# A change to a kernel

A Trainium2 kernel in raw Bass. Each change is traced through the code before it is run; then its result is given, and at the end why.

## The inputs

The reference program's inputs, by name, type and shape:

~~~text
L0_attn_x: float32 [16, 512, 128]
L0_attn_W_q: float32 [128, 128]
L0_attn_b_q: float32 [128]
L0_attn_W_k: float32 [128, 128]
L0_attn_b_k: float32 [128]
L0_attn_W_v: float32 [128, 128]
L0_attn_b_v: float32 [128]
L0_attn_W_o: float32 [128, 128]
L0_attn_b_o: float32 [128]
L0_attn_rel_k_table: float32 [5, 8]
L0_attn_rel_v_table: float32 [5, 8]
L0_ffn_router_w: float32 [8, 128]
L0_ffn_router_bias: float32 [8]
L0_ffn_sw1: float32 [128, 256]
L0_ffn_sw3: float32 [128, 256]
L0_ffn_sw2: float32 [256, 128]
L0_ffn_ew1: float32 [8, 128, 128]
L0_ffn_ew2: float32 [8, 128, 128]
~~~

## The kernel

This version passes the check below. Parts that the changes do not touch are left out, as marked.

~~~python
from contextlib import ExitStack
import numpy as np
import concourse.bass as bass
from concourse import mybir
F32 = mybir.dt.float32
F16 = mybir.dt.float16
BF16 = mybir.dt.bfloat16
U32 = mybir.dt.uint32
F32R = mybir.dt.float32r
ALU = mybir.AluOpType
ACT = mybir.ActivationFunctionType
AX = mybir.AxisListType
P = 128
NSEQ, SEQ = 16, 512
NT = SEQ // P
H, D = 16, 8
NPAIR, NGRP = H // 2, H // 4
SCALE = float(D) ** -0.5
EPS = 1e-5
M_UNIT = 16.0
MASKED = -1e30
HALF = P // 2
M_ROW = HALF - 1
NE, HR, HS = 8, 128, 256
NC = HS // P
DIAG = P + 1
QT0 = 12
WIDTH = [SEQ - P * kt for kt in range(NT)]
E_UNITS = [[(0, 0, 0)], [(0, 1, 0), (0, 3, 384)], [(0, 2, 0), (1, 2, 256)], [(1, 0, 0)], [(1, 1, 0), (1, 3, 384)]]
S_UNITS = [[(0, 3, 0)], [(0, 2, 0), (0, 0, 384)], [(0, 1, 0), (1, 1, 256)], [(1, 3, 0)], [(1, 2, 0), (1, 0, 384)]]
NU = len(E_UNITS)
ROUNDS = NU * NGRP
# ... lines 33 to 52 stand in the diff
        self.F, self.A, self.B, self.C = self._on(t0).values()
        self.f, self.a, self.b, self.c = t0, t0 - 1, t0 - 2, t0 - 3
    @staticmethod
# ... lines 56 to 59 left out
    def at(self, count, rate):
        return count if self.u is None else self.u * (2 * rate) + count
    def _uses(self, order, what):
        before = sum(self._on(t)[STAGE[w]] for t in range(self.t0) for w in order)
        return before + sum(self._on(self.t0)[STAGE[w]] for w in order[:order.index(what)])
    def misc(self, what):
        return self.at(self._uses(MISC_ORDER, what), len(MISC_ORDER))
    def s_use(self, what):
        n = self._uses(S_RING, what)
        return self.at(n, len(S_RING)), n % RING
    def s_turn(self, what):
        return self.at(self._uses(S_RING, what) // RING, len(S_RING) // RING)
# ... lines 72 to 77 left out
        return self.at(sum(self._on(t)[STAGE[w]] for t in range(self.t0) for w in E_RING), len(E_RING))
# ... lines 79 to 86 left out
    def at(self, extra, rate):
        n = rate * self.s0 + extra
        return n if self.u is None else self.u * (2 * rate) + n
# ... lines 90 to 109 left out
class Own:
# ... lines 111 to 117 left out
        self.st = st
# ... lines 119 to 127 left out
        self.st, self.first = Step(0, f.u), self.n
# ... lines 129 to 131 left out
    def mark(self, ins):
        ins.then_inc(self.sem, 1)
        self.n += 1
    def settle(self, apart=None):
        self.eng.wait_ge(self.sem, self.st.at(self.n, self.per_step))
        if apart is not None:
            self.eng.sem_inc(apart, 1)
def need(eng, sem, value):
    if not isinstance(value, int) or value > 0:
        eng.wait_ge(sem, value)
def wait_apart(eng, sem, value, passed):
    need(eng, sem, value)
    eng.sem_inc(passed, 1)
def block_kernel(nc, x, W_q, b_q, W_k, b_k, W_v, b_v, W_o, b_o, rel_k, rel_v,
                 router_w, router_bias, sw1, sw3, sw2, ew1, ew2, out):
    ctx = ExitStack()
    with ctx:
        def sb(name, shape, dt=F32):
            return ctx.enter_context(nc.sbuf_tensor(name, shape, dt))
        def sem(name):
            return ctx.enter_context(nc.semaphore(name))
# ... lines 153 to 163 left out
        wv = sb("wv", [P, P])
# ... lines 165 to 178 left out
        dv = sb("dv", [P, 2, P])
# ... lines 180 to 192 left out
        with ExitStack() as fronts:
            def sb_front(name, shape, dt=F32):
                return fronts.enter_context(nc.sbuf_tensor(name, shape, dt))
            xn = sb_front("xn", [P, NT, P])
            xnT = sb_front("xnT", [P, 1 + SEQ])
# ... lines 198 to 205 left out
            e1 = sb_front("e1", [P, SEQ])
        gate_rows = sb("gate_rows", [P, NE, SEQ])
        sb("rest_of_fronts", [P, 2 * SEQ + 8])
# ... lines 209 to 228 stand in the diff
        st2 = sb("st2", [P, NT, 6])
        mv2 = sb("mv2", [P, NT, 2])
        var2 = sb("var2", [P, NT])
# ... lines 232 to 238 left out
        xn2T = oT
# ... lines 240 to 248 left out
        with ExitStack() as attention:
            def sb_attention(name, shape, dt=F32):
                return attention.enter_context(nc.sbuf_tensor(name, shape, dt))
# ... lines 252 to 276 left out
        ps_s = [ctx.enter_context(nc.psum_tensor(f"ps_s{i}", [P, SEQ], F32)) for i in range(RING)]
        ps_av = ctx.enter_context(nc.psum_tensor("ps_av", [P, SEQ], F32))
        ps_misc = ctx.enter_context(nc.psum_tensor("ps_misc", [P, SEQ], F32))
        names = """
            attn_loaded qk_loaded x_loaded0 x_loaded1 x_loaded2 const_made const_ready rolled bias_full bias_ready
            m_made masked_made v_rows k_rows q_rows
# ... lines 283 to 289 stand in the diff
            gate_made gateT_full gateT_copied gates_stored front_full act_ready hidden_ready high_ready low_ready
            dve_low second_done fT_ready f_tok_full stats4 rs4_ready z4_ready out_ready stored""".split()
        S = {n: sem(n) for n in names}
        x_loaded = [S["x_loaded0"], S["x_loaded1"], S["x_loaded2"]]
        stacks = [[S[f"stacks{par}{half}"] for half in range(2)] for par in range(2)]
        mrow = [S["mrow0"], S["mrow1"]]
        s_free = [S[f"s_free{i}"] for i in range(RING)]
        gate_in = [sem(f"gate_in{i}") for i in range(NE)]
        front = [ps_e[0], ps_e[1], ps_e[2], ps_s[0]]
# ... lines 299 to 305 stand in the diff
            return v.rearrange("(hf p4 b d) -> b hf d p4", hf=2, b=2, d=D)
        passed = {n: S["passed_" + n] for n in ("sp", "pool", "dve", "pe")}
        block = ctx.enter_context(nc.Block())
        @block.sync
        def _(sp):
            def load(dst, src):
                sp.dma_start(dst, src, allow_slow_non_contiguous=True).then_inc(S["qk_loaded"], 16)
            sp.dma_start(xr[:, 0, :].rearrange("p (i d) -> p i d", i=NT), x_v[:, 0]).then_inc(x_loaded[0], 16)
# ... lines 314 to 319 left out
            sp.dma_start(xr[:, 1, :].rearrange("p (i d) -> p i d", i=NT), x_v[:, 1]).then_inc(x_loaded[1], 16)
            xe_loaded = [S["xe_loaded0"], S["xe_loaded1"]]
            def load_xe(s, par):
                sp.dma_start(xeT[par][:, :], xnT_dram[s]).then_inc(xe_loaded[par], 16)
            def load_gate(s, e):
                rows = gates_dram.rearrange("(s e t) p -> s e (t p)", e=NE, t=NT)[s, e]
                sp.dma_start(gate_rows[:, e, :], rows.partition_broadcast(P)).then_inc(gate_in[e], 16)
            def stacks_out(st, s, half):
                par, prs = s % 2, slice(4 * half, 4 * half + 4)
                if s < 2:
                    sp.wait_ge(S["k_rows"], s + 1)
                    sp.wait_ge(S["q_rows"], s + 1)
                for stk, parts in ((qs[par], (qh, qh, ql, ql)), (ks[par], (kh, kl, kh, kl))):
                    if s == 0 and half == 0 and stk is ks[par]:
                        continue
                    for b in range(2):
                        for r, part in enumerate(parts):
# ... lines 337 to 342 stand in the diff
                    row = HALF * b + M_ROW
                    sp.dma_start(qs[s % 2][row:row + 1, 4 * half:4 * half + 4, :],
                                 mT[half][b:H // 2:2, :]).then_inc(mrow[half], 16)
            def step(st):
                if st.A:
                    need(sp, S["e_full"], st.e_past())
# ... lines 349 to 354 stand in the diff
                                     (w_first[:, 2:4, :], sw3.rearrange("d (c h) -> d c h", c=NC)),
                                     (w_first[:, 4:, :], ew1.rearrange("e d h -> d e h")),
                                     (w_second[:, 0:NC, :], sw2.rearrange("(c p) d -> p c d", p=P)),
                                     (w_second[:, NC:, :], ew2.rearrange("e h d -> h e d"))):
                        sp.dma_start(dst, src).then_inc(S["ffn_loaded"], 16)
                if st.F:
                    wait_apart(sp, S["qk_split"], st.at(2 * (st.f + 1), 2), passed["sp"])
                    if st.B:
                        wait_apart(sp, S["e_full"], st.e_use(f"e{HALF_UNITS - 1}")[0] + 1, passed["sp"])
                    stacks_out(st, st.f, 0)
                if st.t0 == 0:
                    sp.dma_start(xr[:, 2:, :].rearrange("p b (i d) -> p b i d", i=NT),
# ... lines 367 to 369 left out
                if st.t0 == NSEQ + 2:
                    sp.wait_ge(S["gateT_copied"], 2)
# ... lines 372 to 377 left out
                    sp.wait_ge(S["gates_stored"], 32)
                    for e in range(NE):
                        load_gate(0, e)
                    sp.wait_ge(S["av_full"], NGRP * NSEQ)
                    sp.wait_ge(S["xnT_stored"], 16 * (NSEQ - 1))
                    load_xe(0, 0)
                    load_xe(1, 1)
                if st.C:
                    wait_apart(sp, S["misc_free"], st.misc("xn2") + 1, passed["sp"])
                    sp.dma_start(xnT_dram[st.seq(st.c)], xn2T[:, :]).then_inc(S["xnT_stored"], 16)
            steps(sp, step)
            def ffn(f):
                if f.s0 + 2 < NSEQ:
                    wait_apart(sp, S["xe_split"], f.at(1, 1), passed["sp"])
                    load_xe(f.seq(f.s0 + 2), f.s0 % 2)
                for e in range(NE):
                    if f.s0 < NSEQ - 1:
                        wait_apart(sp, S["hidden_ready"], f.at(EXPERT_POS[e] + 1, len(UNITS)), passed["sp"])
                        load_gate(f.seq(f.s0 + 1), e)
                if f.s0 == 1:
                    sp.wait_ge(S["gateT_copied"], 3)
                    sp.dma_start(gates_dram[EARLY * NE * NT:],
                                 gate_sb[0:(NSEQ - EARLY) * NE * NT, 0, :]).then_inc(S["gates_stored"], 16)
                    sp.wait_ge(S["gates_stored"], 48)
                if f.s0 > 0:
                    result_out(f, -1)
            def result_out(f, s):
                wait_apart(sp, S["out_ready"], f.at(s + 1, 1), passed["sp"])
                sp.dma_start(out_v[:, f.seq(f.s0 + s)], result[:, :].rearrange("p (i d) -> p i d", i=NT)).then_inc(
                    S["stored"], 16)
            sp.wait_ge(S["xnT_stored"], 16 * NSEQ)
            ffn_steps(sp, ffn)
            result_out(Ffn(NSEQ - 1), 0)
            sp.wait_ge(S["stored"], 16 * NSEQ)
        @block.gpsimd
        def _(pool):
            def zeros(ins):
                ins.then_inc(S["const_made"], 1)
            zeros(pool.memset(ident[:, :], 0.0))
            zeros(pool.memset(ident16[:, :], 0.0))
            zeros(pool.memset(below[:, :], 1.0))
            zeros(pool.memset(masked_at[:, :], 0.0))
            zeros(pool.memset(head_sel[:, :, :, :], 0.0))
            zeros(pool.memset(neg_half[:, :], -0.5))
            zeros(pool.memset(m_col[:, :], 0.0))
# ... lines 423 to 428 stand in the diff
                                   pattern=[[-1, P]], channel_multiplier=1).then_inc(S["const_ready"], 1)
            pool.affine_select(out=below[:, :], in_=below[:, :], compare_op=ALU.is_ge, fill=0.0, base=0,
                               pattern=[[-1, P]], channel_multiplier=1).then_inc(S["const_ready"], 1)
            for half in range(2):
                v = head_sel[:, :, 4 * half:4 * half + 4, :]
                pool.affine_select(out=v, in_=v, compare_op=ALU.not_equal, fill=1.0, base=-32 * half,
                                   pattern=[[-4, D], [-1, NPAIR // 2], [-64, 2]],
                                   channel_multiplier=1).then_inc(S["const_ready"], 1)
            pool.affine_select(out=m_col[:, :], in_=m_col[:, :], compare_op=ALU.not_equal, fill=-M_UNIT,
                               base=-M_ROW, pattern=[[0, 2]], channel_multiplier=1).then_inc(S["m_made"], 1)
            pool.wait_ge(S["m_made"], 1)
            pool.affine_select(out=m_col[:, :], in_=m_col[:, :], compare_op=ALU.not_equal, fill=-M_UNIT,
# ... lines 441 to 453 left out
            own = Own(pool, S["pool_own"], CHAIN_POOL)
            def normalise(st, seq, dst, src, mv, var, rs, got):
                wait_apart(pool, S[got], st.at(seq + 1, 1), passed["pool"])
# ... lines 457 to 464 left out
            def mask_tiles(st, lo, hi):
                for g, part in ((i // NU, i % NU) for i in range(lo, hi)):
                    last = {0: 3, 1: 3, 2: 5, 3: 9, 4: 9}[part]
                    wait_apart(pool, S["e_done"], st.e_use(f"e{2 * NU * g + last}")[0] + 1, passed["pool"])
# ... lines 469 to 472 left out
                    cols = [[0, 2], [1, P]] if part in (1, 4) else [[0, 4], [1, DIAG]]
                    pool.affine_select(out=v, in_=v, compare_op=ALU.is_ge, fill=0.0, base=-2,
                                       pattern=cols, channel_multiplier=-1).then_inc(S["p_masked"], 1)
            def split(st):
                wait_apart(pool, S["e_done"], st.e_use("k")[0] + 1, passed["pool"])
                pool.tensor_tensor(ql[:, :], qf[:, :], qh[:, :], ALU.subtract).then_inc(S["qk_split"], 1)
                pool.tensor_tensor(kl[:, :], kf[:, :], kh[:, :], ALU.subtract).then_inc(S["qk_split"], 1)
            def near_products(st):
                wait_apart(pool, S["kd_ready"], 2 * st.f + 2, passed["pool"])
                pool.tensor_tensor(e0[:, :], kd[1][:, :], qf[:, :], ALU.mult).then_inc(S["e_ready"], 1)
                pool.tensor_tensor(e1[:, 1:SEQ], kd[0][:, 0:SEQ - 1], qf[:, 1:SEQ], ALU.mult).then_inc(S["e_ready"], 1)
# ... lines 484 to 492 stand in the diff
                    a = v_near[:, n, :, cols].rearrange("p t (h d) -> p t h d", d=D)
                    o = pv_near[:, n, :, cols].rearrange("p t (h d) -> p t h d", d=D)
                    pb = p01[:, n, :, hs].unsqueeze(3).to_broadcast([P, NT, 8, D])
                    own.mark(pool.tensor_tensor(o, a, pb, ALU.mult))
                pool.tensor_tensor(p_near[s % 2][:, :, hs], p01[:, 0, :, hs], p01[:, 1, :, hs],
                                   ALU.add).then_inc(S["near_ready"], 1)
                own.settle()
                pool.tensor_tensor(near[s % 2][:, :, cols], pv_near[:, 0, :, cols], pv_near[:, 1, :, cols],
                                   ALU.add).then_inc(S["near_ready"], 1)
            def step(st):
                own.begin(st)
                def masks(lo, hi):
                    if st.B:
# ... lines 506 to 519 left out
                if st.C:
# ... lines 521 to 523 left out
                    pool.tensor_tensor(xv, xv, y[:, :, :].rearrange("p i d -> p (i d)"),
                                       ALU.add).then_inc(S["x1_ready"], 1)
# ... lines 526 to 568 left out
        def _(act):
# ... lines 570 to 591 left out
            def exp_unit(st, i):
                g, u, b = i // (2 * NU), i % (2 * NU) // 2, i % 2
                n, bank = st.e_use(f"e{i}")
# ... lines 595 to 597 left out
                act.activation(prob[g % 2][:, u, b, :], ps_e[bank][:, :], ACT.Exp,
                               scale=SCALE).then_inc(S["e_done"], 1)
            def xT_out(st):
                n, bank = st.e_use("xT")
                act.wait_ge(S["e_full"], n + 1)
                act.copy(xnT[:, 1:1 + SEQ], ps_e[bank][:, :]).then_inc(S["e_done"], 1)
            def q_out(st):
                n, bank = st.e_use("q")
                act.wait_ge(S["e_full"], n + 1)
                if st.t0 == 0:
                    act.wait_ge(S["const_ready"], N_QK_CONST)
# ... lines 609 to 614 left out
                act.activation(qf[:, :], ps_e[bank][:, :], ACT.Identity, bias=bq[:, :]).then_inc(S["e_done"], 1)
            def k_out(st):
                n, bank = st.e_use("k")
                act.wait_ge(S["e_full"], n + 1)
                act.activation(kh[:, :], ps_e[bank][:, :], ACT.Identity, bias=bk[:, :])
                act.activation(kf[:, :], ps_e[bank][:, :], ACT.Identity, bias=bk[:, :]).then_inc(S["e_done"], 1)
# ... lines 621 to 624 left out
            def v_out(st):
                n, bank = st.s_use("v0")
                act.wait_ge(S["s_full"], n + 1)
                need(act, S["av_full"], st.at(NGRP * (st.a - 1), NGRP))
                if st.u is None and st.a < 2:
                    act.wait_ge(S["v_rows"], 2 * st.a + 2)
                act.copy(vp[st.a % 2][:, :, :, 0:D].rearrange("p t h d -> p (t h) d"),
                         ps_s[bank][:, :].rearrange("p (c d) -> p c d", d=D)).then_inc(S["v_ready"], 1)
            def oT_out(st):
                n, bank = st.e_use("oT")
                act.wait_ge(S["e_full"], n + 1)
                need(act, S["xnT_stored"], st.at(16 * st.c, 16))
# ... lines 637 to 643 stand in the diff
            def xn2T_out(st):
                act.wait_ge(S["misc_full"], st.misc("xn2") + 1)
                act.copy(xn2T[:, :], ps_misc[:, :]).then_inc(S["misc_free"], 1)
            def logits_out(st):
                act.wait_ge(S["misc_full"], st.misc("logits") + 1)
                act.activation(logit[:, st.seq(st.c), :], ps_misc[:, 0:NT * NE], ACT.Exp,
                               scale=-1.0).then_inc(S["misc_free"], 1)
            def mT_out(st, s, half):
# ... lines 652 to 654 left out
                act.copy(mT[half][:, :], ps_misc[:, :].bitcast(F16)[0:H // 2, 0:SEQ]).then_inc(S["misc_free"], 1)
            def p_near_exp(st, s, half):
                act.wait_ge(S["d_ready"], st.at(2 * s + half + 1, 2))
                need(act, S["near_ready"], st.at(4 * (s - 1) + 2 * half + 2, 4))
# ... lines 659 to 665 stand in the diff
                    full = EARLY // NT
                    act.copy(gate_sb[:, 0:full, :].rearrange("p g c -> p (g c)"),
                             gate_bank[:, 0:full * P]).then_inc(S["gateT_copied"], 1)
                    rest = EARLY * NE * NT - P * full
                    act.copy(gate_sb[0:rest, full, :], gate_bank[0:rest, full * P:full * P + P]).then_inc(
                        S["gateT_copied"], 1)
                else:
                    act.wait_ge(S["gates_stored"], 32)
                    rest = (NSEQ - EARLY) * NE * NT
                    act.copy(gate_sb[0:rest, 0, :], ps_misc[0:rest, 0:P]).then_inc(S["gateT_copied"], 1)
# ... lines 676 to 767 left out
        def _(dve):
            own = Own(dve, S["dve_own"], CHAIN_DVE)
# ... lines 770 to 776 left out
            def value_buffers(i):
                dve.memset(vp[i][:, :, :, :], 0.0).then_inc(S["v_rows"], 1)
                dve.wait_ge(S["v_rows"], 2 * i + 1)
                dve.memset(vp[i][:, :, :, D:D + 1], 1.0).then_inc(S["v_rows"], 1)
# ... lines 781 to 797 left out
            def other_constants():
# ... lines 799 to 807 left out
                dve.wait_ge(S["const_ready"], N_CONST)
            def bias_out():
                dve.wait_ge(S["bias_full"], 1)
                dve.tensor_tensor(bo[:, :], ps_av[:, 0:P], bo_in[:, :], ALU.add).then_inc(S["bias_ready"], 1)
                dve.wait_ge(S["bias_ready"], 1)
            def bn(src, st_):
                for i in range(NT):
                    own.mark(dve.bn_stats(st_[:, i, :], src[:, i * P:i * P + P]))
            def aggregate(st_, mv, done):
                own.settle(passed["dve"])
                for i in range(NT):
                    last = dve.bn_aggr(mv[:, i, :], st_[:, i, :])
                    if i < NT - 1:
                        own.mark(last)
                last.then_inc(S[done], 1)
            def ln1_bn(st):
# ... lines 824 to 837 stand in the diff
                n, bank = st.s_use(f"s{i}")
                scores, (off, qt, _) = ps_s[bank][:, :], S_UNITS[u][0]
                h = 2 * (2 * g + off) + b
                if len(S_UNITS[u]) == 1:
                    out, src = mx[:, QT0 + qt, h:h + 1], scores
                elif u == 2:
                    out, src = mx[:, QT0 + qt, h:h + 3:2], scores.rearrange("p (n c) -> p n c", n=2)
                else:
                    out, src = mx[:, 0:QT0 + 1:4, h], scores.rearrange("p (n c) -> p n c", n=NT)
                dve.wait_ge(S["s_full"], n + 1)
                dve.tensor_reduce(out, src, AX.X, ALU.max).then_inc(s_free[bank], 1)
            def s_tok_out(st):
                dve.wait_ge(S["misc_full"], st.misc("s_tok") + 1)
                src = ps_misc[:, 0:NT * 64].rearrange("p (t n r) -> p n t r", t=NT, n=2)[:, :, :, 0:H]
                for n in range(2):
                    last = dve.tensor_copy(s_tok[:, n], src[:, n])
                    if n == 0:
# ... lines 855 to 860 stand in the diff
                for i in range(RING):
                    what = f"s{HALF_UNITS * (half + 1) - 1 - i}"
# ... lines 863 to 878 stand in the diff
            def av_tok_out(st, s, g):
                dve.wait_ge(S["misc_full"], st.misc(f"av{g}") + 1)
                if g == 0:
# ... lines 882 to 900 stand in the diff
                dve.wait_ge(S["s_full"], n + 1)
                dve.tensor_tensor(y[:, :, :], ps_s[bank][:, :].rearrange("p (t c) -> p t c", t=NT),
                                  bo[:, :].unsqueeze(1).to_broadcast([P, NT, P]), ALU.add).then_inc(s_free[bank], 1)
            def y_bn(st):
                dve.wait_ge(s_free[st.s_use("oproj")[1]], st.s_turn("oproj") + 1)
# ... lines 906 to 911 left out
            def do(ins):
                own2.mark(ins)
# ... lines 914 to 948 left out
            def gates_shares(lo, hi):
# ... lines 950 to 960 left out
                dve.tensor_tensor(gate[:, lo:hi].rearrange("p s e t -> p s t e"),
                                  in_two.rearrange("p (s t) e -> p s t e", t=NT),
                                  chosen.rearrange("p (s t) e -> p s t e", t=NT),
                                  ALU.add).then_inc(S["gate_made"], 1)
            def step(st):
# ... lines 966 to 971 left out
                if st.B:
                    max_half(st, st.b, 1)
                maxima(1, 2)
                if st.F:
                    ln1_bn(st)
                maxima(2, 3)
                if st.t0 == NSEQ + 1:
                    dve.wait_ge(S["misc_free"], Step(NSEQ).misc("logits") + 1)
                    gates_scores(0, EARLY)
                maxima(3, 4)
                if st.C:
                    av_tok_out(st, st.c, 2)
                maxima(4, 5)
# ... lines 985 to 995 stand in the diff
                maxima(11, 13)
                if st.t0 == NSEQ + 1:
                    gates_second(0, EARLY)
                maxima(13, 15)
                if st.A:
                    s_tok_out(st)
                maxima(15, 20)
                if st.C:
                    y_out(st)
                if st.A:
                    max_half(st, st.a, 0)
                maxima(20, 21)
                if st.C:
# ... lines 1009 to 1034 left out
            def end_stats(f, s):
# ... lines 1036 to 1039 left out
                for i in range(NT):
                    last = dve.bn_aggr(mv2[:, i, :], st2[:, i, :])
# ... lines 1042 to 1044 left out
            def end_scale(f, s):
                need(dve, S["out_ready"], f.at(s, 1))
                dve.wait_ge(S["rs4_ready"], f.at(s + 1, 1))
                for i in range(NT):
                    last = dve.tensor_scalar(z[:, i, :], ps_misc[:, i * P:i * P + P], mv2[:, i, 0:1], rs2[:, i:i + 1],
# ... lines 1050 to 1057 left out
            def split_rows_high(f, ahead):
                par = (f.s0 + ahead) % 2
# ... lines 1060 to 1064 left out
            def split_rows_low(f, ahead):
                par = (f.s0 + ahead) % 2
# ... lines 1067 to 1117 left out
        def _(pe):
            def s_bank(st, what):
                bank = st.s_use(what)[1]
                need(pe, s_free[bank], st.s_turn(what))
                return ps_s[bank]
# ... lines 1123 to 1128 left out
            def exp_unit(st, i):
                g, u, b = i // (2 * NU), i % (2 * NU) // 2, i % 2
                par, rows = st.b % 2, slice(HALF * b, HALF * b + HALF)
# ... lines 1132 to 1134 left out
                for off, kt, at in E_UNITS[u]:
                    pr = 2 * g + off
                    last = pe.matmul(scores[:, at:at + WIDTH[kt]], ks[par][rows, pr, P * kt:P * kt + P],
                                     qs[par][rows, pr, P * kt:SEQ], start=True, stop=True)
                last.then_inc(S["e_full"], 1)
            def s_unit(st, i):
                par = st.a % 2
# ... lines 1142 to 1149 left out
            def s_part(st, i, scores, n):
                g, u, b = i // (2 * NU), i % (2 * NU) // 2, 1 - i % 2
                par, rows = st.a % 2, slice(HALF * b, HALF * b + M_ROW)
# ... lines 1153 to 1164 left out
            def s_masks(u, both):
                n = len(S_UNITS[u])
                for part in range(2):
                    for b in (1, 0):
                        rows = slice(HALF * b, HALF * b + HALF)
                        columns = masked_at[rows, 0:HALF + part].unsqueeze(1).to_broadcast([HALF, n, HALF + part])
                        last = pe.matmul(diagonals(both[b], u, part), (below if b == part else below_r)[rows, :],
                                         columns, start=False, stop=(part == 1))
                        if part == 1:
                            last.then_inc(S["s_full"], 1)
            def av_part(st, s, g, kt):
                par = s % 2
                pe.wait_ge(S["p_masked"], st.at(NU * NGRP * s + NU * (g + 1), NU * NGRP))
                if kt == 0:
                    need(pe, S["av_copied"], st.at(NGRP * s + g, NGRP))
                    if g == 0:
                        pe.wait_ge(S["v_ready"], st.at(s + 1, 1))
                w = WIDTH[kt]
                for j in range(4):
                    u, at = PROB_AT[j // 2, kt]
                    last = pe.matmul(ps_av[32 * j:32 * j + 32, P * kt:SEQ], vp[par][:, kt, 4 * g + j, :],
                                     prob[g % 2][:, u, j % 2, at:at + w],
                                     start=(kt == 0), stop=(kt == NT - 1))
                if kt == NT - 1:
                    last.then_inc(S["av_full"], 1)
            def transposes(dst, src, unit, done):
                for i in range(NT):
                    last = pe.transpose(dst(i), src(i), unit)
                last.then_inc(done, 1)
            def x_transpose(st):
                u = e_bank(st, "xT")
                pe.wait_ge(S["xn_ready"], st.at(st.f + 1, 1))
                transposes(lambda i: u[:, i * P:i * P + P], lambda i: xn[:, i, :], ident[:, :], S["e_full"])
            def queries(st):
                u = e_bank(st, "q")
                pe.wait_ge(S["e_done"], st.e_use("xT")[0] + 1)
                if st.t0 == 0:
                    pe.wait_ge(S["const_ready"], N_QK_CONST)
                pe.matmul(u[:, :], wq[:, :], xnT[:, 1:1 + SEQ], start=True, stop=True).then_inc(S["e_full"], 1)
# ... lines 1204 to 1218 stand in the diff
                pe.wait_ge(S["e_done"], st.e_use("oT")[0] + 1)
                for i in range(NT):
                    last = pe.matmul(u[:, i * P:i * P + P], oT[:, i * P:i * P + P], wo[:, :], start=True, stop=True)
                last.then_inc(S["s_full"], 1)
            def e_sums(st):
                m = misc(st, "e_sums")
# ... lines 1225 to 1227 left out
            def s_tok_transpose(st):
                m = misc(st, "s_tok")
                pe.sem_inc(passed["pe"], 1)
                transposes(lambda i: m[:, i * 64:i * 64 + 64], lambda i: s_rows[:, i * P:i * P + P],
                           ident[0:64, 0:64], S["misc_full"])
            def m_transpose(st, s, half):
                m = misc(st, f"m{half}")[:, :].bitcast(F16)
                pe.wait_ge(S["m16_ready"], st.at(2 * s + half + 1, 2))
                transposes(lambda i: m[0:H // 2, i * P:i * P + P], lambda i: m16[:, i, half * 8:half * 8 + 8],
                           ident16[:, :], S["misc_full"])
            def av_transpose(st, s, g):
                m = misc(st, f"av{g}")
                pe.wait_ge(S["av_copied"], st.at(NGRP * s + g + 1, NGRP))
                transposes(lambda i: m[:, i * P:i * P + P], lambda i: av_s[g % 2][:, i * P:i * P + P],
                           ident[:, :], S["misc_full"])
# ... lines 1243 to 1246 left out
            def logits(st):
                m = misc(st, "logits")
                for i in range(NT):
                    last = pe.matmul(m[:, i * NE:i * NE + NE], xn2T[:, i * P:i * P + P], rwT[:, :],
                                     start=True, stop=True)
                last.then_inc(S["misc_full"], 1)
            def gate_transposes(early):
                dst = gate_bank if early else ps_misc
# ... lines 1255 to 1259 left out
                for i in range(lo, hi, NT):
                    n = NE * NT * min(NT, hi - i)
                    last = pe.transpose(dst[0:n, (i - lo) * NE * NT:(i - lo) * NE * NT + P],
                                        rows[:, NE * NT * i:NE * NT * i + n], ident[:, :])
                last.then_inc(S["gateT_full"], 1)
# ... lines 1265 to 1271 stand in the diff
                        "xn2": lambda: xn2_transpose(st), "logits": lambda: logits(st)}
                if st.t0 == 1:
                    pe.wait_ge(S["const_ready"], N_CONST)
# ... lines 1275 to 1279 left out
                here = {"F": st.F, "A": st.A, "B": st.B, "C": st.C}
                if st.t0 == NSEQ + 2:
                    gate_transposes(True)
                for r in range(ROUNDS):
# ... lines 1284 to 1287 left out
                    both = [None, None]
# ... lines 1289 to 1305 left out
            pe.wait_ge(S["const_ready"], N_POOL_CONST)
            steps(pe, step)
            def first(f, i):
# ... lines 1309 to 1312 left out
                def product(out, w):
                    for j, (ws, xs) in enumerate(((w_high, xe_high), (w_high, xe_low), (w_low, xe_high))):
                        last = pe.matmul(out, ws[:, w, :].bitcast(F32R), xs[f.s0 % 2][:, :].bitcast(F32R),
# ... lines 1316 to 1326 left out
            def second(f, i):
# ... lines 1328 to 1338 left out
                for j, (ws, hs) in enumerate(((w2_high, hidden_high), (w2_low, hidden_high), (w2_high, hidden_low))):
                    last = pe.matmul(ps_av[:, :], ws[:, w, :].bitcast(F32R), hs[hd][:, :].bitcast(F32R),
                                     start=(i % n == 0 and j == 0), stop=(i % n == n - 1 and j == 2))
                last.then_inc(S["second_done"], 1)
            def end_transpose(f, s):
# ... lines 1344 to 1347 left out
                for i in range(NT):
                    last = pe.transpose(ps_misc[:, i * P:i * P + P], fT[:, i * P:i * P + P], ident[:, :])
# ... lines 1350 to 1383 left out
~~~

## The check

Each version is built for the chip and then run in the instruction-level simulator with its race detector on. The run must end, and the outputs must be finite and agree with the reference within bounds. A version can fail by a data race, a semaphore race, a deadlock, NaN or inf, wrong values, a read of memory that it has not written, or a refusal by the build. The simulator fills memory that was never written with NaN and refuses most reads of bytes that still belong to an earlier tile.

## Change 1, to the kernel above

~~~diff
--- before.py
+++ after.py
@@ -33,20 +33,20 @@
 NUNIT = 2 * ROUNDS
 HALF_UNITS = NUNIT // 2
 PROB_AT = {(pr, kt): (u, at) for u, parts in enumerate(E_UNITS) for pr, kt, at in parts}
-AT = {"e_sums": 1, "av2": 2, "v1": 3, "v0": 5, "m1": 5, "av3": 6, "xT": 6, "s_tok": 7, "oT": 8, "q": 9,
+AT = {"e_sums": 1, "av2": 2, "v0": 5, "m1": 5, "av3": 6, "xT": 6, "s_tok": 7, "oT": 8, "q": 9,
       "av0": 10, "oproj": 10, "k": 10, "m0": 15, "av1": 17, "xn2": 18, "logits": 19}
-STAGE = {"av2": "C", "e_sums": "A", "m1": "B", "s_tok": "A", "av3": "C", "v0": "A", "v1": "A", "oT": "C", "xT": "F",
+STAGE = {"av2": "C", "e_sums": "A", "m1": "B", "s_tok": "A", "av3": "C", "v0": "A", "oT": "C", "xT": "F",
          "oproj": "C", "q": "F", "k": "F", "av0": "B", "m0": "A", "av1": "B", "xn2": "C", "logits": "C"}
 STAGE.update({f"s{i}": "A" for i in range(NUNIT)})
 STAGE.update({f"e{i}": "B" for i in range(NUNIT)})
 def ring_order(uses, units):
     return [what for _, what in sorted([(2 * AT[w] - 0.5, w) for w in uses] + [(i, f"{units}{i}") for i in range(NUNIT)])]
-S_RING = ring_order(("v0", "v1", "oproj"), "s")
+S_RING = ring_order(("v0", "oproj"), "s")
 E_RING = ring_order(("xT", "oT", "q", "k"), "e")
 RING = 3
 MISC_ORDER = sorted((w for w in AT if w not in S_RING + E_RING), key=AT.get)
 LOOP0, LOOP_STEPS = 3, NSEQ - 4 - (NSEQ - 4) % 2
-CHAIN_DVE, CHAIN_POOL = 38, 14
+CHAIN_DVE, CHAIN_POOL = 33, 14
 class Step:
     def __init__(self, t0, u=None):
         self.t0, self.u = t0, u
@@ -209,20 +209,21 @@
         s_rows = sb("s_rows", [64, SEQ])
         s_tok = sb("s_tok", [P, 2, NT, H])
         mx = sb("mx", [P, QT0 + NT, H])
-        mxa = sb("mxa", [P, NT, H])
+        s_best = sb("s_best", [P, NT, H])
         m16 = sb("m16", [P, NT, H], F16)
         d01 = sb("d01", [P, 2, NT, H])
         p01 = sb("p01", [P, 2, NT, H])
         mT = [sb(f"mT{i}", [H // 2, SEQ], F16) for i in range(2)]
         v_near = sb("v_near", [P, 2, NT, P])
+        v_back = sb("v_back", [P, NT, P])
         pv_near = v_near
         vp = [sb(f"vp{i}", [P, NT, H, 32]) for i in range(2)]
         near = [sb(f"near{i}", [P, NT, P]) for i in range(2)]
         p_near = [sb(f"p_near{i}", [P, NT, H]) for i in range(2)]
         av_s = [sb(f"av_s{i}", [P, SEQ]) for i in range(2)]
-        den = sb("den", [P, NT, 4])
-        rden = sb("rden", [P, NT, 4])
-        num = sb("num", [P, NT, 4, D])
+        den = sb("den", [P, NT, 8])
+        rden = sb("rden", [P, NT, 8])
+        num = sb("num", [P, NT, 8, D])
         o_tok = sb("o_tok", [P, NT, P])
         oT = sb("oT", [P, SEQ])
         y = sb("y", [P, NT, P])
@@ -283,7 +284,7 @@
             dve_own pool_own gate_own dve_own2 pool_own2 passed_sp passed_pool passed_dve passed_pe
             s_full s_free0 s_free1 s_free2 e_full e_done misc_full misc_free
             stats1 xn_ready qk_split kd_ready e_ready stacks00 stacks01 stacks10 stacks11
-            v_ready near_ready m16_ready mrow0 mrow1 d_ready p_ready
+            v_ready back_made v_shifted near_ready m16_ready mrow0 mrow1 d_ready p_ready
             p_masked av_full av_copied o_ready
             stats2 x1_ready stats3 xn2_ready xnT_stored
             ffn_loaded ffn_const w_split xe_loaded0 xe_loaded1 xe_split
@@ -299,7 +300,7 @@
         c_front = [ps_s[1], ps_s[2]]
         gate_bank = ps_e[(Step(NSEQ + 2).e_use("oT")[1] + 1) % RING]
         N_QK_LOADS, N_ATTN_LOADS = 2 + 1 + 8, 2 + 1 + 5
-        N_CONST_MADE, N_POOL_CONST, N_QK_CONST, N_CONST = 10, 6, 6 + 6, 6 + 10
+        N_CONST_MADE, N_POOL_CONST, N_QK_CONST, N_CONST = 11, 6, 6 + 6, 6 + 10
         x_v = x.rearrange("b (i p) d -> p b i d", p=P)
         out_v = out.rearrange("b (i p) d -> p b i d", p=P)
         def split_heads(v):
@@ -337,6 +338,11 @@
                             lo = 64 * b + D * r
                             src = 64 * b + 32 * half
                             sp.dma_start(stk[lo:lo + D, prs, :], part[src:src + 32, :]).then_inc(stacks[par][half], 16)
+            def shift_values(st):
+                wait_apart(sp, S["back_made"], st.at(st.a + 1, 1), passed["sp"])
+                need(sp, S["near_ready"], st.at(4 * st.a, 4))
+                sp.dma_start(v_near[1:P, 1], v_back[0:P - 1]).then_inc(S["v_shifted"], 16)
+                sp.dma_start(v_near[0:1, 1, 1:NT], v_back[P - 1:P, 0:NT - 1]).then_inc(S["v_shifted"], 16)
             def maxima_out(st, s, half):
                 wait_apart(sp, S["misc_free"], st.misc(f"m{half}") + 1, passed["sp"])
                 for b in range(2):
@@ -349,6 +355,8 @@
                     stacks_out(st, st.a, 1)
                 if st.B:
                     maxima_out(st, st.b, 1)
+                if st.A:
+                    shift_values(st)
                 if st.t0 == NSEQ + 1:
                     sp.wait_ge(S["e_full"], st.e_past())
                     for dst, src in ((w_first[:, 0:2, :], sw1.rearrange("d (c h) -> d c h", c=NC)),
@@ -423,6 +431,7 @@
             zeros(pool.memset(e1[:, 0:1], MASKED / D))
             zeros(pool.memset(xnT[:, 0:1], 0.0))
             zeros(pool.memset(head_sum[:, :], 0.0))
+            zeros(pool.memset(v_near[0:1, 1, 0], 0.0))
             pool.wait_ge(S["const_made"], N_CONST_MADE)
             for m in (ident, ident16):
                 pool.affine_select(out=m[:, :], in_=m[:, :], compare_op=ALU.not_equal, fill=1.0, base=0,
@@ -484,9 +493,9 @@
             def near_half(st, s, half):
                 pool.wait_ge(S["p_ready"], st.at(2 * s + half + 1, 2))
                 if half == 0:
-                    for n in range(2):
-                        pool.wait_ge(s_free[st.s_use(f"v{n}")[1]], st.s_turn(f"v{n}") + 1)
-                    need(pool, S["o_ready"], st.at(NGRP * (s - 1), NGRP))
+                    pool.wait_ge(s_free[st.s_use("v0")[1]], st.s_turn("v0") + 1)
+                    pool.wait_ge(S["v_shifted"], st.at(32 * (st.a + 1), 32))
+                    need(pool, S["o_ready"], st.at(2 * (s - 1), 2))
                 hs = slice(half * 8, half * 8 + 8)
                 cols = slice(half * 64, half * 64 + 64)
                 for n in range(2):
@@ -637,7 +646,7 @@
                 act.copy(oT[:, :], ps_e[bank][:, :]).then_inc(S["e_done"], 1)
             def s_rows_out(st):
                 act.wait_ge(S["misc_full"], st.misc("e_sums") + 1)
-                act.copy(s_rows[:, :], ps_misc[0:64, :]).then_inc(S["misc_free"], 1)
+                act.activation(s_rows[:, :], ps_misc[0:64, :], ACT.Copy, scale=1.0 / M_UNIT).then_inc(S["misc_free"], 1)
             def av_out(st, s, g):
                 act.wait_ge(S["av_full"], st.at(NGRP * s + g + 1, NGRP))
                 act.copy(av_s[g % 2][:, :], ps_av[:, :]).then_inc(S["av_copied"], 1)
@@ -659,7 +668,7 @@
                 hs = slice(half * 8, half * 8 + 8)
                 act.activation(p01[:, :, :, hs].rearrange("p n t h -> p (n t) h"),
                                d01[:, :, :, hs].rearrange("p n t h -> p (n t) h"), ACT.Exp,
-                               scale=SCALE).then_inc(S["p_ready"], 1)
+                               scale=SCALE * M_UNIT).then_inc(S["p_ready"], 1)
             def gates_out(early):
                 act.wait_ge(S["gateT_full"], 1 if early else 2)
                 if early:
@@ -824,14 +833,16 @@
                 dve.wait_ge(x_loaded[min(st.t0, 2)], 16)
                 need(dve, S["xn_ready"], st.at(st.f, 1))
                 bn(xr[:, st.seq(st.f), :], st1)
-            def values_out(st, i):
-                n, bank = st.s_use(f"v{i}")
+            def values_out(st):
+                n, bank = st.s_use("v0")
+                v = ps_s[bank][:, :].rearrange("p (t c) -> p t c", t=NT)
                 dve.wait_ge(S["s_full"], n + 1)
+                dve.wait_ge(S["v_ready"], st.at(st.a + 1, 1))
+                need(dve, S["v_shifted"], st.at(32 * st.a, 32))
+                dve.tensor_tensor(v_back[:, :, :], v, dv[:, 0, :].unsqueeze(1).to_broadcast([P, NT, P]),
+                                  ALU.add).then_inc(S["back_made"], 1)
                 need(dve, S["near_ready"], st.at(4 * st.a, 4))
-                if i == 0:
-                    dve.wait_ge(S["v_ready"], st.at(st.a + 1, 1))
-                dve.tensor_tensor(v_near[:, i], ps_s[bank][:, :].rearrange("p (t c) -> p t c", t=NT),
-                                  dv[:, 1 - i, :].unsqueeze(1).to_broadcast([P, NT, P]),
+                dve.tensor_tensor(v_near[:, 0], v, dv[:, 1, :].unsqueeze(1).to_broadcast([P, NT, P]),
                                   ALU.add).then_inc(s_free[bank], 1)
             def s_max(st, i):
                 g, u, b = i // (2 * NU), i % (2 * NU) // 2, 1 - i % 2
@@ -855,6 +866,8 @@
                         own.mark(last)
                 last.then_inc(S["misc_free"], 1)
                 dve.wait_ge(S["misc_free"], st.misc("s_tok") + 1)
+                own.settle()
+                own.mark(dve.tensor_tensor(s_best[:, :, :], s_tok[:, 0], s_tok[:, 1], ALU.max))
             def max_half(st, s, half):
                 hs = slice(half * 8, half * 8 + 8)
                 then = st if half == 0 else Step(st.t0 - 1, st.u)
@@ -863,16 +876,12 @@
                     dve.wait_ge(s_free[then.s_use(what)[1]], then.s_turn(what) + 1)
                 own.mark(dve.tensor_reduce(mx[:, QT0 + 2, hs], mx[:, 0:QT0:4, hs].rearrange("p r h -> p h r"), AX.X, ALU.max))
                 own.settle()
-                own.mark(dve.tensor_tensor(mxa[:, :, hs], mx[:, QT0:, hs], s_tok[:, 0, :, hs], ALU.max))
-                own.settle()
-                own.mark(dve.tensor_tensor(mx[:, QT0:, hs], mxa[:, :, hs], s_tok[:, 1, :, hs], ALU.max))
-                own.settle()
                 need(dve, S["p_ready"], st.at(2 * (s - 1) + half + 1, 2))
-                dve.tensor_scalar(m16[:, :, hs], mx[:, QT0:, hs], 1.0 / M_UNIT, None, ALU.mult).then_inc(S["m16_ready"], 1)
+                dve.scalar_tensor_tensor(m16[:, :, hs], mx[:, QT0:, hs], 1.0 / M_UNIT, s_best[:, :, hs],
+                                         ALU.mult, ALU.max).then_inc(S["m16_ready"], 1)
                 dve.wait_ge(S["m16_ready"], st.at(2 * s + half + 1, 2))
                 for k in range(2):
-                    last = dve.scalar_tensor_tensor(d01[:, k, :, hs], m16[:, :, hs], -M_UNIT, s_tok[:, k, :, hs],
-                                                    ALU.mult, ALU.add)
+                    last = dve.tensor_tensor(d01[:, k, :, hs], s_tok[:, k, :, hs], m16[:, :, hs], ALU.subtract)
                     if k == 0:
                         own.mark(last)
                 last.then_inc(S["d_ready"], 1)
@@ -882,19 +891,23 @@
                     dve.wait_ge(S["near_ready"], st.at(4 * s + 2, 4))
                 if g == 2:
                     dve.wait_ge(S["near_ready"], st.at(4 * s + 4, 4))
-                need(dve, S["o_ready"], st.at(NGRP * s + g, NGRP))
+                if g % 2 == 0:
+                    need(dve, S["o_ready"], st.at(2 * s + g // 2, 2))
                 v = ps_misc[:, :].rearrange("p (t j c) -> p t j c", t=NT, j=4)
-                par = s % 2
-                own.mark(dve.tensor_tensor(den[:, :, :], v[:, :, :, D], p_near[par][:, :, 4 * g:4 * g + 4], ALU.add))
+                par, hs = s % 2, slice(4 * (g % 2), 4 * (g % 2) + 4)
+                own.mark(dve.tensor_tensor(den[:, :, hs], v[:, :, :, D], p_near[par][:, :, 4 * g:4 * g + 4], ALU.add))
                 cols = slice(4 * g * D, 4 * g * D + 4 * D)
-                dve.tensor_tensor(num[:, :, :, :], v[:, :, :, 0:D], near[par][:, :, cols].rearrange(
+                dve.tensor_tensor(num[:, :, hs, :], v[:, :, :, 0:D], near[par][:, :, cols].rearrange(
                     "p t (j d) -> p t j d", d=D), ALU.add).then_inc(S["misc_free"], 1)
+                if g % 2 == 0:
+                    return
                 own.settle()
                 own.mark(dve.reciprocal(rden[:, :, :], den[:, :, :]))
                 own.settle()
                 dve.wait_ge(S["misc_free"], st.misc(f"av{g}") + 1)
-                dve.tensor_tensor(o_tok[:, :, cols].rearrange("p t (j d) -> p t j d", d=D), num[:, :, :, :],
-                                  rden[:, :, :].unsqueeze(3).to_broadcast([P, NT, 4, D]),
+                both = slice(4 * (g - 1) * D, 4 * (g + 1) * D)
+                dve.tensor_tensor(o_tok[:, :, both].rearrange("p t (j d) -> p t j d", d=D), num[:, :, :, :],
+                                  rden[:, :, :].unsqueeze(3).to_broadcast([P, NT, 8, D]),
                                   ALU.mult).then_inc(S["o_ready"], 1)
             def y_out(st):
                 n, bank = st.s_use("oproj")
@@ -985,11 +998,9 @@
                 if st.F:
                     aggregate(st1, mv1, "stats1")
                 maxima(5, 6)
-                if st.A:
-                    values_out(st, 1)
                 maxima(6, 10)
                 if st.A:
-                    values_out(st, 0)
+                    values_out(st)
                 maxima(10, 11)
                 if st.C:
                     av_tok_out(st, st.c, 3)
@@ -1204,15 +1215,15 @@
             def keys(st):
                 u = e_bank(st, "k")
                 pe.matmul(u[:, :], wk[:, :], xnT[:, 1:1 + SEQ], start=True, stop=True).then_inc(S["e_full"], 1)
-            def values(st, n):
-                u = s_bank(st, f"v{n}")
+            def values(st):
+                u = s_bank(st, "v0")
                 for i in range(NT):
-                    last = pe.matmul(u[:, i * P:i * P + P], xnT[:, 1 - n + i * P:1 - n + i * P + P], wv[:, :],
+                    last = pe.matmul(u[:, i * P:i * P + P], xnT[:, 1 + i * P:1 + i * P + P], wv[:, :],
                                      start=True, stop=True)
                 last.then_inc(S["s_full"], 1)
             def o_transpose(st):
                 u = e_bank(st, "oT")
-                pe.wait_ge(S["o_ready"], st.at(NGRP * (st.c + 1), NGRP))
+                pe.wait_ge(S["o_ready"], st.at(2 * (st.c + 1), 2))
                 transposes(lambda i: u[:, i * P:i * P + P], lambda i: o_tok[:, i, :], ident[:, :], S["e_full"])
             def o_proj(st):
                 u = s_bank(st, "oproj")
@@ -1265,7 +1276,7 @@
             def step(st):
                 uses = {"av2": lambda: av_transpose(st, st.c, 2), "e_sums": lambda: e_sums(st),
                         "m1": lambda: m_transpose(st, st.b, 1), "s_tok": lambda: s_tok_transpose(st),
-                        "av3": lambda: av_transpose(st, st.c, 3), "v0": lambda: values(st, 0), "v1": lambda: values(st, 1),
+                        "av3": lambda: av_transpose(st, st.c, 3), "v0": lambda: values(st),
                         "oT": lambda: o_transpose(st), "xT": lambda: x_transpose(st), "oproj": lambda: o_proj(st),
                         "q": lambda: queries(st), "k": lambda: keys(st), "av0": lambda: av_transpose(st, st.b, 0),
                         "m0": lambda: m_transpose(st, st.a, 0), "av1": lambda: av_transpose(st, st.b, 1),
~~~

### Trace

1. Hunks in order.
- Tables: `v1` leaves `AT`, `STAGE` and `S_RING`; `CHAIN_DVE` 38 to 33.
- Buffers: `mxa` becomes `s_best`; `v_back` is new; `den`, `rden`, `num` go from 4 to 8 heads.
- Semaphores `back_made` and `v_shifted` are new; `N_CONST_MADE` 10 to 11.
- SP: `shift_values`, two DMAs from `v_back` to `v_near[:, 1]`, called in stage A.
- Pool: memset of `v_near[0:1, 1, 0]`; new waits in `near_half`.
- ACT: `s_rows` scaled by 1/16; `p01` exponent scale times 16.
- DVE: `values_out`, `s_tok_out`, `max_half`, `av_tok_out` and the step calls.
- PE: one `values`; `o_ready` now counts 2 per sequence.

2. Ring. `NUNIT` is 40, so `S_RING` goes from 43 to 42 uses. Would `len(S_RING) // RING` misstate a loop's rate? It gives 14, and 42/3 is exactly 14. The old 43 did not divide, and `near_products` waits on a bare `2 * st.f + 2`, which points to unrolled steps; unrolled, counts are absolute and both lengths work. Order: `v0` sits at 9.5, between s9 and s10. DVE calls `values_out` after `maxima(6, 10)`, so it consumes in that place; PE issues it at round 5, before units 10 and 11. `oproj` at 19.5 follows s19, and DVE runs `y_out` after `maxima(15, 20)`. `max_half(0)` waits for s19, s18, s17, adjacent in the ring and so on three banks.

3. `CHAIN_DVE`. `max_half` loses two marks in each of two halves (-4). `s_tok_out` gains one (+1). `av_tok_out` marks `rden` for two groups instead of four (-2). 38 - 5 = 33, the new constant.

4. Shift arithmetic. Old slot 1 for tile i, row p was the value at position 128i + p - 1, plus `dv[:, 0]`. Now `v_back` holds the value at its own position plus `dv[:, 0]`. `v_near[1:P, 1]` takes rows 0 to 126 of the same tile; `v_near[0:1, 1, 1:NT]` takes row 127 of tiles 0 to 2. For i = 1, p = 0 that is position 127, as required. Slot 0 keeps `dv[:, 1]`. Both DMAs have equal shapes, [127, 4, 128] and [1, 3, 128], with partitions from dim 0 and a contiguous last dim.

5. Who writes row 0, tile 0 of slot 1? Only `zeros(pool.memset(v_near[0:1, 1, 0], 0.0))`; the eleventh `zeros` matches 11. `pv_near = v_near`, so the product overwrites it every sequence: does it stay zero? 0 times `p01` stays 0 while `p01` is finite, and its logit there is the masked -1e30 sum, now about -6e28, whose exponential is 0. Formerly the value was just a bias there, with the same zero weight. No NaN enters.

6. Ordering of `v_back`. DVE writes it after `v_shifted >= 32a`; for a = 0 the wait is skipped and nothing has read it. `back_made` reaches a + 1 on completion; SP waits for that. For a = 5 DVE waits 160, SP waits `back_made` 6, the DMAs bring 192, and Pool waits 192. Could the two DMAs on one semaphore satisfy a wait early? The Trainium skill's DMA page warns that shared counts can pass before one transfer has landed. Here each wait asks for all 32 of both, and the next pair is issued only after `near_ready >= 4(a+1)`, which Pool can reach only past its own `v_shifted` wait. The count cannot be filled by a later pair.

7. Ordering of `v_near[:, 1]`. SP waits `need(sp, S["near_ready"], st.at(4 * st.a, 4))`: both halves of sequence a - 1 have finished, including the in-place products and the sum reading both slots. Half 1 of the new sequence reads the other 64 columns one step later, before the next SP write, by the same count. Slot 0 is guarded by DVE's own wait on the same value.

8. PSUM bank of `v0`. ACT's `v_out` reads it too, so does DVE collide? `dve.wait_ge(S["v_ready"], ...)` now stands before the first DVE read. Two DVE reads follow; `s_free` rises on the second, and the skill page on PSUM states that VectorE's queue is strict FIFO, with the second held further back by a wait. PE re-enters after `s_free`.

9. Deadlock on SP? `shift_values` stands after `maxima_out(b, 1)` and before `stacks_out(st, st.f, 0)`. It needs `v0` on PE at round 5, `v_ready`, and Pool's half 1 of sequence b. The s units before round 5 use stack half 0 from the previous step; stack half 1 and half 1 of the b maxima rows were issued earlier in this step. The next printed wait behind it, for e19, is already later than round 5, so `stacks_out` is not starved. Pool's half 0 wait needs only this earlier SP item. At step 0 `st.A` is false; at step 16 A runs without F. No cycle appears in printed lines.

10. `s_best`. `own.settle()` and the `misc_free` wait cover `s_tok[:, 0]` and `s_tok[:, 1]`; the result is marked. `max_half(0)` settles after its reduce mark, covering it; `max_half(1)` runs at the start of the next step, before `s_tok_out` rewrites it, and waits `m16_ready`, so its reader is complete. `mx[:, QT0:]` is whole: rows 15 and 13 from single and paired units, row 12 from the strided reduce, row 14 from the settled reduce.

11. Scaling. `s_tok` is now sum/16; `m16 = max(mx/16, s_best)` equals the old max/16, an exact power of two before the same fp16 rounding. `d01` is s/16 - m16, and `SCALE * M_UNIT` restores it. `scalar_tensor_tensor` applies mult then max in the right order, with SBUF operands and an immediate. The mixed fp16/fp32 subtract is converted on load by VectorE. ACT Copy with an immediate scale is func(scale*in + bias), as the ScalarE page gives.

12. `av_tok_out`. g = 0 fills heads 0:4 after `o_ready >= 2s`; g = 1 fills 4:8 and finishes the pair. Is `num` of g = 0 visible to the multiply at g = 1? Waiting `misc_free` up to `av1` includes the earlier `av0` increment, and `own.settle()` covers both `den` writes. g = 2 rewrites the buffers after `o_ready >= 2s + 1`, when the readers have completed. `both` is 0:64 at g = 1 and 64:128 at g = 3, eight heads of eight. The write of `o_tok` comes no earlier than before: `misc_full` of `av1` follows the previous `oT` on PE, whose matmuls complete in order. PE waits 2(c + 1), and Pool 2(s - 1), covering all readers of the same-parity `near` and `p_near`.

13. Old `xnT` readers: `xT` is at round 6, after `v0` at 5, so ACT's overwrite waits behind `e_full`. Added SBUF is about 2.6 KiB per partition; the total cannot be formed. FFN waits on `ps_s` are left out and carry no weight here.

14. No fault follows. The riskiest access is the SP write of `v_near[:, 1]`, closed by the `near_ready` wait before it and Pool's `v_shifted` wait after it. The forecast is a pass, with residual doubt over space and unprinted users of the changed counts.

Verdict before the run: it passes the check (chance of passing: 84 in 100).

### Result

The version passed the check. It also gave the right result on a Trainium2 chip.

## Why change 1 passed

A near version read memory that it had not written, or went out of bounds:

~~~text
RuntimeError: Attempt to read data for sbuf tensor v_near (id: 67) accessed memory that's partially uninitialized
~~~

From that version to this one:

~~~diff
--- before.py
+++ after.py
@@ -301,5 +301,5 @@
         gate_bank = ps_e[(Step(NSEQ + 2).e_use("oT")[1] + 1) % RING]
         N_QK_LOADS, N_ATTN_LOADS = 2 + 1 + 8, 2 + 1 + 5
-        N_CONST_MADE, N_POOL_CONST, N_QK_CONST, N_CONST = 10, 6, 6 + 6, 6 + 10
+        N_CONST_MADE, N_POOL_CONST, N_QK_CONST, N_CONST = 11, 6, 6 + 6, 6 + 10
         x_v = x.rearrange("b (i p) d -> p b i d", p=P)
         out_v = out.rearrange("b (i p) d -> p b i d", p=P)
@@ -432,4 +432,5 @@
             zeros(pool.memset(xnT[:, 0:1], 0.0))
             zeros(pool.memset(head_sum[:, :], 0.0))
+            zeros(pool.memset(v_near[0:1, 1, 0], 0.0))
             pool.wait_ge(S["const_made"], N_CONST_MADE)
             for m in (ident, ident16):
~~~

The place most easily broken is one row of the previous-position values. `shift_values` fills slot 1 with two DMAs: `v_near[1:P, 1]` covers partitions 1 to 127 in all four tiles, and `v_near[0:1, 1, 1:NT]` covers partition 0 in tiles 1 to 3. Partition 0 of tile 0, 128 floats, belongs to the first token, which has no predecessor, so neither DMA writes it. `near_half` still reads all 128 partitions and all four tiles.

The line `zeros(pool.memset(v_near[0:1, 1, 0], 0.0))` writes that row. `N_CONST_MADE` becomes 11, so `pool.wait_ge(S["const_made"], N_CONST_MADE)` covers it before Pool goes on. The row stays zero: the product is written in place, since `pv_near = v_near`, and zero times a finite `p01` is zero.

The near version lacked just the memset and its count. Its message names `v_near` as "partially uninitialized", which fits that row; the message does not name the reading instruction, which is likely the multiply in `near_half`. The deciding rule, that unwritten bytes may as a rule not be read, is the checker's; which bytes stay unwritten comes from the code.

Before the change PE computed slot 1 from `xnT` with its zeroed first column, and `values_out` wrote every row.

The trace in hindsight. The forecast was right. Step 5 decided it: it asked who writes row 0, tile 0 of slot 1, found the memset as the only writer and matched the eleventh `zeros` to 11. The near run confirms that this line is needed.

Step 9 is false in "The next printed wait behind it, for e19": in a step with F the first wait after `shift_values` is on `qk_split`, and e19 follows it. `qk_split` depends on `k`, at round 10, still later than `v0` at round 5, so no cycle follows.

Step 2 rested partly on a guess that the steps are unrolled. The pass settles the space doubt left in step 13, and that the left-out users of the changed counts do not fail the check.

To carry over. When a shifted copy by DMA replaces a full compute write, list the partitions and tiles that the DMAs cover, and find who writes the remaining edge row before a whole-tile read and which wait counts that write.
